# A change to a kernel

A Trainium2 kernel in raw Bass. Each change is traced through the code before it is run; then its result is given, and at the end why.

## The inputs

The reference program's inputs, by name, type and shape:

~~~text
x: float32 [10000, 768]
src: int32 [12500]
dst: int32 [12500]
L0_gnn_norm_g: float32 [768]
L0_gnn_norm_b: float32 [768]
L0_gnn_W1: float32 [768, 768]
L0_gnn_a_src1: float32 [4, 192]
L0_gnn_a_dst1: float32 [4, 192]
L0_gnn_b1: float32 [768]
L0_gnn_W2: float32 [768, 192]
L0_gnn_a_src2: float32 [2, 96]
L0_gnn_a_dst2: float32 [2, 96]
L0_gnn_b2: float32 [192]
L0_gnn_Wu: float32 [960, 768]
L0_gnn_bu: float32 [768]
L1_gnn_W_fc: float32 [64, 64]
L1_gnn_attn_l: float32 [12, 64]
L1_gnn_attn_r: float32 [12, 64]
L1_gnn_W_res: float32 [64, 64]
L2_gnn_W: float32 [768, 768]
L2_gnn_b: float32 [768]
L3_gnn_W1: float32 [768, 768]
L3_gnn_b1: float32 [768]
L3_gnn_W2: float32 [768, 768]
L3_gnn_b2: float32 [768]
~~~

## The kernel

This version passes the check below. Parts that the changes do not touch are left out, as marked.

~~~python
import concourse.bass as bass
from concourse import mybir
from concourse.alu_op_type import AluOpType as ALU
from contextlib import ExitStack
F32 = mybir.dt.float32
F32R = mybir.dt.float32r
BF16 = mybir.dt.bfloat16
I32 = mybir.dt.int32
ACT = mybir.ActivationFunctionType
AX = mybir.AxisListType
P = 128
N = 10000
E = 12500
D = 768
NT = (N + P - 1) // P
LAST_ROWS = N - (NT - 1) * P
GROUP = 4
NC = -(-E // (P * GROUP)) * GROUP
# ... lines 19 to 21 left out
EP, EC = 125, 100
FAR = 20000
# ... lines 24 to 26 left out
KC = D // P
HALF = D // 2
H_MAX = 12
AGG_W = D + H_MAX
# ... lines 31 to 33 left out
SC = SG * GROUP
# ... lines 35 to 43 stand in the diff
    def __init__(self, sem, per):
        self.sem, self.per = sem, per
# ... lines 46 to 49 left out
    def link(self, eng, ins):
        self.n += 1
        ins.then_inc(self.sem, 1)
        eng.wait_ge(self.sem, self.base + self.n)
# ... lines 54 to 59 left out
    def sem(name):
        held.append(nc.alloc_semaphore(prefix + name))
        return held[-1]
# ... lines 63 to 96 left out
def build(nc, a, out):
    dram = lambda name, shape, dt=F32: nc.dram_tensor(name, shape, dt, kind="Internal").ap()
    packed = dram("packed", ((NC + 2) * P, 2))
    agg = dram("agg", (N, AGG_W))
    h1 = dram("h1", (N, C1))
    sc1 = dram("sc1", (N, 10))
    h2 = dram("h2", (N, HX))
    out2 = dram("out2", (N, 192))
    u = dram("u", (N, CU))
# ... lines 106 to 111 stand in the diff
        def sb(name, shape, dt=F32):
            return ctx.enter_context(nc.sbuf_tensor(name, shape, dt))
        g = {
# ... lines 115 to 122 left out
            "one_i": sb("one_i", [P, NT], I32), "sq": sb("sq", [P, NT]),
# ... lines 124 to 126 left out
            "cont_f": sb("cont_f", [NC, P]), "cont_b": sb("cont_b", [NC, P]),
# ... lines 128 to 134 stand in the diff
            g["rows_x"] = mid_sb("rows_x", [P, SC, D + 25])
# ... lines 136 to 151 left out
    def to(self, t):
        while self.t < t:
            self.step(self.t)
            self.t += 1
def rest_groups(eng, g, body):
    total = eng.value_load(g["total_i"][0:1, 0:1], min_val=0, max_val=E)
    with eng.If(total > SG * GROUP * P):
        with eng.Fori(0, (NG - SG) // 2) as k:
# ... lines 160 to 166 stand in the diff
        def overlay(name, *makers):
# ... lines 168 to 174 left out
        sem = semaphores(nc, ctx, "fr_")
# ... lines 176 to 183 left out
        scrap = sb("scrap", [P, 1])
        const = sb("const", [P, C1])
# ... lines 186 to 190 left out
        (w1_hi, w1_lo), (ring, kept_rows, stage) = overlay(
            "a",
            lambda s: (s("w1_hi", [P, KC, C1], F32R), s("w1_lo", [P, KC, C1], F32R)),
            lambda s: (lambda r: (r[:, 0:GROUP * 2 * C1].rearrange("p (c k f) -> p c k f", c=GROUP, k=2),
                                  r[:, 0:SC * 2 * HX].rearrange("p (c k f) -> p c k f", c=SC, k=2),
                                  s("stage", [P, GROUP, 2, HX])))(s("rows", [P, SC * 2 * HX])))
# ... lines 197 to 203 stand in the diff
            return s("w1t", [96, 8, D]), s("w2x", [96, 8, HB]), s("att2", [96, 2, 192]), early
# ... lines 205 to 217 left out
        def late_tiles(s):
            return {n: s(n, shape, dt) for n, shape, dt in (
# ... lines 220 to 244 stand in the diff
        pa = ctx.enter_context(nc.psum_tensor("fr_pa", [P, 512], F32))
        pb = ctx.enter_context(nc.psum_tensor("fr_pb", [P, 512], F32))
        HALF1 = C1 // 2
# ... lines 248 to 250 left out
        built, turned, hi_done, split_done = sem("built"), sem("turned"), sem("hi_done"), sem("split_done")
# ... lines 252 to 259 stand in the diff
                                                                  sem("wu_rounded"), sem("wu_ready"))
        up_made, up_const = sem("up_made"), sem("up_const")
        edges_in, consts, pads, padded, counted, offset, ranks = (sem("edges_in"), sem("consts"), sem("pads"), sem("padded"),
                                                                  sem("counted"), sem("offset"), sem("ranks"))
        packs, slots, hots, hist, deg_done, deg_root, node_done, sc_stored = (
            sem("packs"), sem("slots"), sem("hots"), sem("hist"), sem("deg_done"), sem("deg_root"), sem("node_done"), sem("sc_stored"))
# ... lines 266 to 268 left out
        counted2, offset2, ranked2, turned2, ranks2, slots2, packs2 = (sem("counted2"), sem("offset2"), sem("ranked2"), sem("turned2"),
# ... lines 270 to 276 stand in the diff
                self.scored, self.up, self.edges, self.edges_up = sem(tag + "scored"), sem(tag + "up"), sem(tag + "edges"), sem(tag + "edges_up")
# ... lines 278 to 292 left out
        @block.sync
# ... lines 294 to 311 stand in the diff
                    sp.wait_ge(built if t - UNROLL < NT else turned, t - UNROLL + 1)
                sp.dma_start(ins[0:n, slot, :], tile_rows(a["x"], tile_of(t))).then_inc(loaded[slot], 16)
            def store(t):
                slot, n = t % UNROLL, rows_of(tile_of(t))
                if t < NT:
                    sp.wait_ge(out_ready, 2 * t + 2)
                    sp.dma_start(tile_rows(h1, t), outs[0:n, slot, :]).then_inc(stored[slot], 16)
# ... lines 319 to 363 left out
            sp.wait_ge(packs, 16 * EC)
            sp.dma_start(pt["sd_r"][:, :, :], packed[P:P + NC * P, :].rearrange("(c j) w -> c j w", j=P)).then_inc(reloaded, 16)
            sp.dma_start(pt["prv"][:, :], packed.rearrange("(c j) w -> c j w", j=P)[0:NC, P - 1, 1:2],
                         allow_slow_non_contiguous=True).then_inc(reloaded, 16)
            sp.dma_start(pt["nxt"][:, :], packed.rearrange("(c j) w -> c j w", j=P)[2:NC + 2, 0, 1:2],
                         allow_slow_non_contiguous=True).then_inc(reloaded, 16)
# ... lines 370 to 375 stand in the diff
            sp.dma_start(pt["nxt"][:, :], packed2.rearrange("(c j) w -> c j w", j=P)[2:NC + 2, 0, 1:2],
# ... lines 377 to 383 left out
        def _(pool):
# ... lines 385 to 401 left out
                                    fill=1.0, base=-(P - 1), pattern=[[0, 1]], channel_multiplier=1).then_inc(consts, 1)
# ... lines 403 to 408 stand in the diff
            pool.wait_ge(padded, 16)
            pool.wait_ge(ranks, 1)
            bound = pool.to_reg((NC + 2) * P - 1)
            def place(first, turn):
                if first:
                    pool.wait_ge(packs, turn * (16 * GROUP))
                nc.gpsimd.tensor_copy(pt["ix4"][:, :], pt["rank_i"][:, bass.ds(turn * GROUP, GROUP)]).then_inc(slots, 1)
# ... lines 416 to 418 left out
                for j in range(GROUP):
                    nc.gpsimd.indirect_dma_start(packed, bass.IndirectOffsetOnAxis(ap=pt["ix4"][:, j:j + 1], axis=0),
                                                 pt["rec4"][:, j, :], None, bounds_check=bound,
                                                 oob_is_err=False).then_inc(packs, 16)
            place(False, 0)
            with pool.Fori(1, EC // GROUP) as i:
# ... lines 425 to 443 stand in the diff
                nc.gpsimd.indirect_dma_start(dest, None, table, bass.IndirectOffsetOnAxis(ap=index, axis=0),
                                             bounds_check=N - 1, oob_is_err=False).then_inc(done, inc)
# ... lines 446 to 481 left out
            def put(l, c, table, wide):
                pool.wait_ge(l.kept, c + 1)
                nc.gpsimd.indirect_dma_start(table, bass.IndirectOffsetOnAxis(ap=g["put_i"][:, c:c + 1], axis=0),
                                             gt["sums"][:, c % GROUP, 0:wide], None,
                                             bounds_check=N - 1, oob_is_err=False).then_inc(l.put[c % GROUP], 16)
            def sum_rest(l, table, rows, into, wide):
                def body(r):
# ... lines 489 to 494 left out
                    for j in range(GROUP):
                        pool.wait_ge(l.r_kept, r * GROUP + (j + 1))
                        take_wait(nc, g, gt["scr"][:, 3 + j:4 + j])
                        nc.gpsimd.indirect_dma_start(into, bass.IndirectOffsetOnAxis(ap=gt["ixr"][:, 2, j:j + 1], axis=0),
                                                     gt["sums"][:, j, 0:wide], None,
                                                     bounds_check=N - 1, oob_is_err=False).then_inc(l.r_put, 16)
# ... lines 501 to 529 left out
        def _(dve):
            v, n = nc.vector, [0]
            def link(made):
                n[0] += 1
                made.then_inc(dve_self, 1)
                dve.wait_ge(dve_self, n[0])
# ... lines 536 to 538 left out
            link(v.tensor_copy(pt["rec"][:, :, 0], pt["s_i"][:, :]))
            link(v.tensor_copy(pt["rec"][:, :, 1], pt["d_i"][:, :]))
            link(v.tensor_tensor(pt["diff"][:, :], pt["rec"][:, :, 0], pt["rec"][:, :, 1], ALU.not_equal))
            link(v.tensor_tensor(pt["same"][:, :], pt["rec"][:, :, 0], pt["rec"][:, :, 1], ALU.is_equal))
            v.tensor_tensor_scan(pt["rank"][:, :], pt["diff"][:, :], pt["zero"][:, :], 0.0, ALU.add, ALU.add).then_inc(counted, 1)
            link(v.tensor_scalar(pt["hi_i"][:, :], pt["d_i"][:, :], 7, None, ALU.arith_shift_right))
            link(v.tensor_scalar(pt["lo_i"][:, :], pt["d_i"][:, :], P - 1, None, ALU.bitwise_and))
            link(v.tensor_copy(pt["hi_f"][:, :], pt["hi_i"][:, :]))
            link(v.tensor_copy(pt["lo_f"][:, :], pt["lo_i"][:, :]))
            dve.wait_ge(offset, 1)
            link(v.tensor_scalar(pt["rank"][:, :], pt["rank"][:, :], pb[0:EP, 0:1], float(P - 1 - FAR), ALU.add, ALU.add))
            link(v.tensor_tensor(pt["rank"][:, :], pt["rank"][:, :], pt["diff"][:, :], ALU.mult))
# ... lines 551 to 584 stand in the diff
                if t >= 2:
# ... lines 586 to 612 left out
            def step(t):
# ... lines 614 to 618 left out
                if t < T:
# ... lines 620 to 641 stand in the diff
            dve.wait_ge(hist, EC // HC)
            v.tensor_scalar(pt["deg"][:, :], pa[:, 0:NT], 1.0, None, ALU.add).then_inc(deg_done, 1)
            link(v.tensor_copy(g["own"][:, :], pa[:, NT:2 * NT]))
            link(v.tensor_scalar(g["own1"][:, :], g["own"][:, :], 1.0, None, ALU.add))
            link(v.tensor_scalar(g["has_own"][:, :], g["own"][:, :], 1.0, None, ALU.min))
            link(v.tensor_tensor(g["has_in"][:, :], pt["deg"][:, :], g["own1"][:, :], ALU.subtract))
            link(v.tensor_scalar(g["has_in"][:, :], g["has_in"][:, :], 1.0, None, ALU.min))
# ... lines 649 to 665 stand in the diff
            link(v.tensor_copy(sc_o[:, :, 8], g["own"][:, :]))
# ... lines 667 to 675 left out
            link(v.tensor_copy(pt["dst_c"][:, :], pb[:, 128:128 + NC]))
# ... lines 677 to 715 left out
            link(v.tensor_scalar(pt["tmp_c"][:, :], pt["dst_c"][:, :], -float(FAR), None, ALU.add))
            link(v.tensor_tensor(pt["tmp_c"][:, :], pt["tmp_c"][:, :], g["last_c"][:, :], ALU.mult))
            link(v.tensor_scalar(pt["tmp_c"][:, :], pt["tmp_c"][:, :], float(FAR), None, ALU.add))
            v.tensor_copy(g["put_i"][:, :], pt["tmp_c"][:, :]).then_inc(lists_done, 1)
# ... lines 720 to 729 left out
            link(v.tensor_tensor_scan(pt["rank2"][:, :], multi[:, :], pt["c2f"][:, :], 0.0, ALU.add, ALU.add))
            v.tensor_copy(pt["tot2"][:, :], pt["rank2"][:, P - 1:P]).then_inc(counted2, 1)
            link(v.tensor_copy(pt["rec2"][:, :, 0], g["src_i"][:, 0:NC]))
            link(v.tensor_copy(pt["rec2"][:, :, 1], pt["dst_c"][:, :]))
            bg.to(AT_R2 + 1)
            dve.wait_ge(offset2, 1)
            link(v.tensor_scalar(pt["rank2"][:, :], pt["rank2"][:, :], pb[0:NC, 0:1], float(P - 1 - FAR), ALU.add, ALU.add))
            link(v.tensor_tensor(pt["rank2"][:, :], pt["rank2"][:, :], multi[:, :], ALU.mult))
            link(v.tensor_copy(g["total2_i"][:, :], pb[:, 1:2]))
# ... lines 739 to 744 stand in the diff
            vb = pt["vb"]
            for r in range(3):
                bg.to(AT_V + 2 * r + 1)
                dve.wait_ge(v_made, r + 1)
                v.tensor_copy(vb[:, :, :].rearrange("p k c -> p (k c)")[:, 512 * r:512 * r + 512], pa[:, :]).then_inc(v_read, 1)
# ... lines 750 to 754 left out
                link(v.tensor_tensor(wu[:, s, s * P:(s + 1) * P], wu[:, s, s * P:(s + 1) * P], g["ident"][:, :], ALU.add))
# ... lines 756 to 770 left out
            for s in range(KC):
                bg.to(AT_LO + s + 1)
                dve.wait_ge(wu_rounded, s + 1)
                v.tensor_tensor(wu_lo[:, s, :], wu[:, s, :], wu_hi[:, s, :].bitcast(F32), ALU.subtract).then_inc(wu_ready, 1)
# ... lines 775 to 777 left out
            v.memset(scrap[:, :], 0.0).then_inc(up_made, 1)
            bg.to(AT_L2)
            dve.wait_ge(reloaded2, 48)
# ... lines 781 to 786 stand in the diff
            link(v.tensor_copy(pt["s2b"][:, 0:P - 1], pt["s2f"][:, 1:P]))
            link(v.tensor_tensor(pt["c2f"][:, :], dst, pt["prv"][:, :].to_broadcast([NC, P]), ALU.is_equal))
# ... lines 789 to 803 left out
            link(v.tensor_tensor(pt["tmp_c"][:, :], pt["tmp_c"][:, :], pb[:, 400:400 + NC], ALU.mult))
            link(v.tensor_scalar(pt["tmp_c"][:, :], pt["tmp_c"][:, :], float(FAR), None, ALU.add))
# ... lines 806 to 947 left out
# ... lines 948 to 966 stand in the diff
                nc.scalar.activation(root[:, s2, :], mv[:, s2, 1:2], ACT.Sqrt, bias=g["eps"][:, 0:1]).then_inc(rooted, 1)
            def normalise(t):
# ... lines 969 to 971 left out
                if t >= 2:
                    act.wait_ge(turned, t - 1)
# ... lines 974 to 980 left out
            def copy_out(t):
# ... lines 982 to 984 left out
                nc.scalar.activation(outs[:, slot, :].rearrange("p (a f) -> p a f", a=2), prods[t % 2][:, :, 0:HALF1],
                                     ACT.Copy).then_inc(prod_read, 1)
            def step(t):
# ... lines 988 to 991 left out
# ... lines 992 to 997 stand in the diff
            nc.scalar.activation(g["sq"][:, :], pt["deg"][:, :], ACT.Sqrt).then_inc(deg_root, 1)
            for s in range(KC):
                bg.to(AT_LO + s)
                act.wait_ge(wu_made, 1)
                nc.scalar.activation(wu_hi[:, s, :], pt["wu"][:, s, :], ACT.Copy).then_inc(wu_rounded, 1)
# ... lines 1003 to 1033 left out
        def _(pe):
            ident = g["ident"]
            pe.wait_ge(consts, 10)
            pe.wait_ge(counted, 1)
# ... lines 1038 to 1055 stand in the diff
                    for q in (2 * h, 2 * h + 1):
# ... lines 1057 to 1076 stand in the diff
                else:
# ... lines 1078 to 1100 left out
            def step(t):
                if t < T:
                    turn_over(t)
# ... lines 1104 to 1115 stand in the diff
            bg.to(AT_LISTS)
            pe.wait_ge(reloaded, 48)
            nc.tensor.transpose(pb[:, 0:NC], pt["sd_r"][:, :, 0], idn)
            nc.tensor.transpose(pb[:, 128:128 + NC], pt["sd_r"][:, :, 1], idn).then_inc(lists_up, 1)
# ... lines 1120 to 1125 left out
            nc.tensor.transpose(pb[:, 400:400 + NC], pt["is_last"][:, :], idn).then_inc(rows_up, 1)
# ... lines 1127 to 1129 left out
            nc.tensor.matmul(pb[0:NC, 0:1], pt["before"][0:NC, 0:NC], pt["tot2"][:, :], start=True, stop=True)
# ... lines 1131 to 1136 stand in the diff
                bg.to(AT_V + 2 * r)
# ... lines 1138 to 1151 left out
                made.then_inc(up_const, 1)
# ... lines 1153 to 1158 stand in the diff
            pe.wait_ge(rows_done2, 1)
            nc.tensor.matmul(pb[:, 200:200 + NC], pt["carry_r"][:, :].to_broadcast([NC, P]), idn, start=True, stop=True)
            nc.tensor.transpose(pb[:, 300:300 + NC], pt["end_r"][:, :], idn)
            nc.tensor.transpose(pb[:, 400:400 + NC], pt["is_last"][:, :], idn).then_inc(rows_up2, 1)
# ... lines 1163 to 1224 left out
def update_pass(nc, g, u, out2, x1, sc3):
    with ExitStack() as ctx:
        def sb(name, shape, dt=F32):
            return ctx.enter_context(nc.sbuf_tensor("up_" + name, shape, dt))
        sem = semaphores(nc, ctx, "up_")
# ... lines 1230 to 1233 left out
        part, scrap = sb("part", [P, 2, 24]), sb("scrap", [P, 1])
        stats, mv = sb("stats", [P, 2, 2, 6]), sb("mv", [P, 2, 2])
        root, rstd, shift = sb("root", [P, 2, 1]), sb("rstd", [P, 2, 1]), sb("shift", [P, 2, 1])
        turned_ps = ctx.enter_context(nc.psum_tensor("up_turned_ps", [P, 2, 512], F32))
        prods = [ctx.enter_context(nc.psum_tensor(f"up_prod{i}", [P, 2, 512], F32)) for i in range(2)]
# ... lines 1239 to 1242 left out
        padded, turned, copied, multiplied, prod_read = sem("padded"), sem("turned"), sem("copied"), sem("multiplied"), sem("prod_read")
# ... lines 1244 to 1350 left out
                    made = nc.tensor.transpose(turned_ps[:, slot % 2, k * P:(k + 1) * P], o2[:, slot, k * P:(k + 1) * P], g["ident"][:, :])
# ... lines 1352 to 1369 left out
def third_layer(nc, g, x1, sc3, agg):
# ... lines 1371 to 1373 left out
    with ExitStack() as ctx:
        def sb(name, shape, dt=F32):
            return ctx.enter_context(nc.sbuf_tensor("l1_" + name, shape, dt))
        sem = semaphores(nc, ctx, "l1_")
# ... lines 1378 to 1389 left out
        scrap = sb("scrap", [P, 1 + GROUP])
# ... lines 1391 to 1394 left out
        pa = ctx.enter_context(nc.psum_tensor("l1_pa", [P, 512], F32))
        pb = ctx.enter_context(nc.psum_tensor("l1_pb", [P, 512], F32))
# ... lines 1397 to 1421 left out
        ident = g["ident"]
# ... lines 1423 to 1466 left out
                nc.gpsimd.tensor_copy(ix[:, 2, :], g["put_i"][:, bass.ds(r * GROUP + SC, GROUP)]).then_inc(r_copied, 1)
# ... lines 1468 to 1480 left out
            def link(made):
                n[0] += 1
                made.then_inc(dve_self, 1)
                dve.wait_ge(dve_self, n[0])
# ... lines 1485 to 1757 left out
def multi_sum(nc, g, tag, table, weights, bias):
    with ExitStack() as ctx:
        def sb(name, shape, dt=F32):
            return ctx.enter_context(nc.sbuf_tensor(f"{tag}s_{name}", shape, dt))
        sem = semaphores(nc, ctx, f"{tag}s_")
        rows = sb("rows", [P, S2, D])
        scrap = sb("scrap", [P, 3])
# ... lines 1765 to 1767 left out
        w_st = sb("w_st", [P, KC, D])
# ... lines 1769 to 1879 left out
def heads_pass(nc, g, a, x1, agg, x2):
    H, F = 12, D
    with ExitStack() as ctx:
        def sb(name, shape, dt=F32):
            return ctx.enter_context(nc.sbuf_tensor("hds_" + name, shape, dt))
        sem = semaphores(nc, ctx, "hds_")
# ... lines 1886 to 1890 left out
        w_st = sb("w_st", [P, 2, P])
        stats, mv = sb("stats", [P, 2, 2, 6]), sb("mv", [P, 2, 2])
        root, rstd, shift = sb("root", [P, 2, 1]), sb("rstd", [P, 2, 1]), sb("shift", [P, 2, 1])
        scrap, scrap_p = sb("scrap", [P, 1]), sb("scrap_p", [P, 1])
        turned_ps = ctx.enter_context(nc.psum_tensor("hds_turned_ps", [P, 2 * KC, P], F32))
        prods = [ctx.enter_context(nc.psum_tensor(f"hds_prod{i}", [P, 2, 512], F32)) for i in range(2)]
# ... lines 1897 to 1901 left out
        turned, hi_done, multiplied, prod_read = sem("turned"), sem("hi_done"), sem("multiplied"), sem("prod_read")
# ... lines 1903 to 1957 left out
                v.scalar_tensor_tensor(own_w[:, slot % 2, :], more[:, slot, F:F + H], g["has_in"][:, bass.ds(t, 1)],
                                       g["has_own"][:, bass.ds(t, 1)].to_broadcast([P, H]), ALU.mult, ALU.add).then_inc(owned, 1)
# ... lines 1960 to 1962 left out
                v.scalar_tensor_tensor(x[:, s2, :], more[:, slot, 0:F], g["has_in"][:, bass.ds(t, 1)], x[:, s2, :],
                                       ALU.mult, ALU.add).then_inc(built, 1)
# ... lines 1965 to 2043 left out
                    nc.tensor.transpose(turned_ps[:, KC + s, :], row[:, slot, s * P:(s + 1) * P], g["ident"][:, :])
                pe.wait_ge(built, t + 1)
                for s in range(KC):
                    made = nc.tensor.transpose(turned_ps[:, s, :], x[:, slot % 2, s * P:(s + 1) * P], g["ident"][:, :])
# ... lines 2048 to 2065 left out
def conv_pass(nc, g, tag, table, out, res=None, last=False):
    with ExitStack() as ctx:
        def sb(name, shape, dt=F32):
            return ctx.enter_context(nc.sbuf_tensor(f"{tag}_{name}", shape, dt))
        sem = semaphores(nc, ctx, f"{tag}_")
# ... lines 2071 to 2080 left out
        scrap, scrap_p = sb("scrap", [P, 1]), sb("scrap_p", [P, 1])
        stats, mv = sb("stats", [P, 2, 2, 6]), sb("mv", [P, 2, 2])
        root, rstd, shift = sb("root", [P, 2, 1]), sb("rstd", [P, 2, 1]), sb("shift", [P, 2, 1])
        w_hi, w_lo, const = g["w_hi"], g["w_lo"], g["w_const"]
        turned_ps = ctx.enter_context(nc.psum_tensor(f"{tag}_turned_ps", [P, 8, P], F32))
        prods = [ctx.enter_context(nc.psum_tensor(f"{tag}_prod{i}", [P, 2, 512], F32)) for i in range(2)]
# ... lines 2087 to 2090 left out
        turned, hi_done, split_done = sem("turned"), sem("hi_done"), sem("split_done")
# ... lines 2092 to 2113 left out
                nc.gpsimd.tensor_copy(ix[:, slot:slot + 1], g["one_i"][:, bass.ds(t, 1)]).then_inc(indexed, 1)
# ... lines 2115 to 2126 left out
                v.scalar_tensor_tensor(x[:, s2, :], more[:, slot, :], g["has_in"][:, bass.ds(t, 1)], x[:, s2, :],
                                       ALU.mult, ALU.add).then_inc(built, 1)
# ... lines 2129 to 2233 left out
                    made = nc.tensor.transpose(turned_ps[:, s, :], x[:, slot % 2, s * P:(s + 1) * P], g["ident"][:, :])
# ... lines 2235 to 2269 left out
~~~

## The check

Each version is built for the chip and then run in the instruction-level simulator with its race detector on. The run must end, and the outputs must be finite and agree with the reference within bounds. A version can fail by a data race, a semaphore race, a deadlock, NaN or inf, wrong values, a read of memory that it has not written, or a refusal by the build. The simulator fills memory that was never written with NaN and refuses most reads of bytes that still belong to an earlier tile.

## Change 1, to the kernel above

~~~diff
--- before.py
+++ after.py
@@ -35,9 +35,9 @@
 HB, HX, HC = 198, 196, 10
 C1 = 4 * HB
 CU = D + 24
-AT_HIST, AT_NODE, AT_RELOAD, AT_LISTS = 4, 15, 26, 30
+AT_HIST, AT_NODE, AT_RELOAD, AT_LISTS = 4, 25, 29, 31
 AT_V, AT_LO, AT_OWN = 38, 60, 71
-AT_R2, AT_L2 = 35, 68
+AT_R2, AT_L2 = 36, 68
 AT_A, AT_B = 98, 138
 assert EP * EC == E and NT % UNROLL == 3
 class Count:
@@ -106,6 +106,7 @@
     x1 = dram("x1", (N, D + 25))
     sc3 = dram("sc3", (N, 25))
     packed2 = dram("packed2", ((NC + 2) * P, 2))
+    sources = dram("sources", (NT * P, 1))
     x2 = dram("x2", (2 * N, D))
     x3 = dram("x3", (2 * N, D))
     with ExitStack() as ctx:
@@ -128,7 +129,7 @@
             "row_f": sb("row_f", [H_MAX, NC]), "row_b": sb("row_b", [H_MAX, NC]),
             "w_up": sb("w_up", [P, 2, CU]), "v_sum": sb("v_sum", [P, 24]),
         }
-        first_layers(nc, g, a, packed, packed2, agg, h1, sc1, h2, out2, u, x2, x3)
+        first_layers(nc, g, a, packed, packed2, sources, agg, h1, sc1, h2, out2, u, x2, x3)
         with ExitStack() as mid:
             def mid_sb(name, shape, dt=F32):
                 return mid.enter_context(nc.sbuf_tensor(name, shape, dt))
@@ -160,7 +161,7 @@
             for j in (0, 1):
                 with eng.If(total > k * (2 * GROUP * P) + (SG + j) * GROUP * P):
                     body(k * 2 + j)
-def first_layers(nc, g, a, packed, packed2, agg, h1, sc1, h2, out2, u, x2, x3):
+def first_layers(nc, g, a, packed, packed2, sources, agg, h1, sc1, h2, out2, u, x2, x3):
     with ExitStack() as ctx:
         def sb(name, shape, dt=F32):
             return ctx.enter_context(nc.sbuf_tensor("fr_" + name, shape, dt))
@@ -197,7 +198,7 @@
         (w1, w_st), hots_, (wu_hi, wu_lo) = overlay(
             "b",
             lambda s: (s("w1", [P, KC, D]), s("w_st", [P, KC, C1])),
-            lambda s: {"lo_hot": s("lo_hot", [EP, 2, HC * P], BF16), "hi_hot": s("hi_hot", [EP, 2, HC * 4 * NT], BF16)},
+            lambda s: {"lo_hot": s("lo_hot", [EP, 2, HC * P], BF16), "hi_hot": s("hi_hot", [EP, 2, HC * 2 * NT], BF16)},
             lambda s: (s("wu_hi", [P, KC, CU], F32R), s("wu_lo", [P, KC, CU], F32R)))
         def setup_tiles(s):
             early = {n: s(n, [EP, EC], dt) for n, dt in (("s_i", I32), ("d_i", I32), ("hi_i", I32), ("lo_i", I32), ("zero", F32))}
@@ -220,25 +221,25 @@
                 ("wu", [P, KC, CU], F32), ("vb", [P, 2, D], F32), ("vx", [P, D], F32),
                 ("is_last", [NC, P], F32), ("end_r", [NC, P], F32), ("val", [NC, P], F32),
                 ("s2f", [NC, P], F32), ("s2b", [NC, P], F32), ("c2f", [NC, P], F32), ("c2b", [NC, P], F32), ("tot2", [NC, 1], F32),
-                ("rank2", [NC, P], F32), ("rec2", [P, NC, 2], F32), ("rank2_i", [P, NC], I32), ("ix2", [P, GROUP], I32),
+                ("rank2", [NC, P], F32), ("rec2", [P, NC, 2], F32), ("rank2_i", [P, NC], I32), ("ix2", [P, 2, GROUP], I32),
+                ("from_r", [P, NC], F32), ("fr2", [P, GROUP], F32),
                 ("rc2", [P, GROUP, 2], F32))}
         def prep_tiles(s):
             return {n: s(n, shape, dt) for n, shape, dt in (
-                ("hi_f", [EP, EC], F32), ("lo_f", [EP, EC], F32), ("src_hi", [EP, EC], F32), ("src_lo", [EP, EC], F32),
-                ("rec", [EP, EC, 2], F32),
+                ("hi_f", [EP, EC], F32), ("lo_f", [EP, EC], F32), ("rec", [EP, EC, 2], F32),
                 ("diff", [EP, EC], F32), ("same", [EP, EC], F32), ("rank", [EP, EC], F32),
                 ("rank_i", [EP, EC], I32), ("ix4", [EP, GROUP], I32), ("rec4", [EP, GROUP, 2], F32),
                 ("pad", [P, (NC + 2) * 2], F32),
                 ("dst_c", [P, NC], F32), ("sd_r", [NC, P, 2], F32), ("prv", [NC, 1], F32), ("nxt", [NC, 1], F32),
                 ("carry_r", [NC, 1], F32),
-                ("tmp_c", [P, NC], F32), ("deg", [P, NT], F32), ("node", [P, NT], F32), ("node_f", [P, NT], F32), ("one_f", [P, NT], F32), ("tmp_n", [P, NT], F32),
+                ("tmp_c", [P, NC], F32), ("deg", [P, NT], F32), ("node", [P, NT], F32), ("node_f", [P, NT], F32), ("one_r", [NT, P], F32),
                 ("all_f", [NC, 1], F32), ("all_b", [NC, 1], F32),
                 ("before", [P, P], F32), ("scr_p", [P, 8], F32))}
         (w1t, w2x, att2, early), pt, gt = overlay("c", setup_tiles, late_tiles, graph_tiles)
         pt.update(prep_tiles(sb))
         pt.update(early)
         pt.update(hots_)
-        b_col, g_col, b1_col = sb("b_col", [P, KC]), sb("g_col", [P, KC]), sb("b1_col", [96, 8])
+        b_col, g_col, b1_col, c_col = sb("b_col", [P, KC]), sb("g_col", [P, KC]), sb("b1_col", [96, 8]), sb("c_col", [96, 8])
         b2_col, w_fc, att_t = sb("b2_col", [P, 2]), sb("w_fc", [64, 64]), sb("att_t", [64, 2, 12])
         turned_ps = ctx.enter_context(nc.psum_tensor("fr_turned_ps", [P, 8, P], F32))
         prods = [ctx.enter_context(nc.psum_tensor(f"fr_prod{i}", [P, 2, 512], F32)) for i in range(2)]
@@ -252,8 +253,9 @@
         multiplied, prod_read, out_ready = sem("multiplied"), sem("prod_read"), sem("out_ready")
         spread, rooted, shifted = sem("spread"), sem("rooted"), sem("shifted")
         dve_self = sem("dve_self")
-        w1_in, w2_in, small_in, wu_in = sem("w1_in"), sem("w2_in"), sem("small_in"), sem("wu_in")
-        w1_turned, w1t_act, w1t_dve = sem("w1_turned"), sem("w1t_act"), sem("w1t_dve")
+        w1_in, w2_in, small_in, wu_in = [sem(f"w1_in{s}") for s in range(KC)], sem("w2_in"), sem("small_in"), sem("wu_in")
+        att1_in = sem("att1_in")
+        w1_turned, w1t_act, bias_ps, bias_read = sem("w1_turned"), sem("w1t_act"), sem("bias_ps"), sem("bias_read")
         w2_made, folded, st_act, st_dve = sem("w2_made"), sem("folded"), sem("st_act"), sem("st_dve")
         const_ps, const_read, w1_rounded, w1_ready = sem("const_ps"), sem("const_read"), sem("w1_rounded"), sem("w1_ready")
         up_zero, v_made, v_read, wu_made, wu_rounded, wu_ready = (sem("up_zero"), sem("v_made"), sem("v_read"), sem("wu_made"),
@@ -270,7 +272,7 @@
                                                                        sem("ranks2"), sem("slots2"), sem("packs2"))
         padded2, packs2_r, reloaded2, rows_done2, rows_up2, lists_up2 = (sem("padded2"), sem("packs2_r"), sem("reloaded2"),
                                                                          sem("rows_done2"), sem("rows_up2"), sem("lists_up2"))
-        placed2 = sem("placed2")
+        placed2, padded3, named, named_in = sem("placed2"), sem("padded3"), sem("named"), sem("named_in")
         class Layer:
             def __init__(self, tag):
                 self.zeroed, self.scores_in, self.fetched = sem(tag + "zeroed"), sem(tag + "scores_in"), sem(tag + "fetched")
@@ -294,18 +296,9 @@
         def _(sp):
             sp.dma_start(pt["s_i"][:, :], a["src"].rearrange("(p c) -> p c", p=EP)).then_inc(edges_in, 16)
             sp.dma_start(pt["d_i"][:, :], a["dst"].rearrange("(p c) -> p c", p=EP)).then_inc(edges_in, 16)
-            sp.dma_start(w1[:, :, :], a["L0_gnn_W1"].rearrange("(s p) c -> p s c", p=P)).then_inc(w1_in, 16)
             sp.dma_start(w2x[:, :, 0:192], a["L0_gnn_W2"].rearrange("(q p) c -> p q c", p=96)).then_inc(w2_in, 16)
-            sp.dma_start(att2[:, 0, :], a["L0_gnn_a_src2"].rearrange("h c -> (h c)").partition_broadcast(96)).then_inc(w2_in, 16)
-            sp.dma_start(att2[:, 1, :], a["L0_gnn_a_dst2"].rearrange("h c -> (h c)").partition_broadcast(96)).then_inc(w2_in, 16)
-            with nc.allow_non_contiguous_dma(reason="small transposed loads"):
-                for k, name in enumerate(("L0_gnn_a_src1", "L0_gnn_a_dst1")):
-                    for q in range(8):
-                        sp.dma_start(w2x[:, q, 196 + k:197 + k], a[name][q // 2, 96 * (q % 2):96 * (q % 2) + 96].rearrange("(p o) -> p o", o=1)
-                                     ).then_inc(w2_in, 16)
-                sp.dma_start(b_col[:, :], a["L0_gnn_norm_b"].rearrange("(s p) -> p s", p=P)).then_inc(small_in, 16)
-                sp.dma_start(g_col[:, :], a["L0_gnn_norm_g"].rearrange("(s p) -> p s", p=P)).then_inc(small_in, 16)
-                sp.dma_start(b1_col[:, :], a["L0_gnn_b1"].rearrange("(q p) -> p q", p=96)).then_inc(small_in, 16)
+            for s in range(KC):
+                sp.dma_start(w1[:, s, :], a["L0_gnn_W1"][s * P:(s + 1) * P, :]).then_inc(w1_in[s], 16)
             def load(t):
                 slot, n = t % UNROLL, rows_of(tile_of(t))
                 if t >= UNROLL:
@@ -370,6 +363,8 @@
             bg.to(AT_L2 - 3)
             sp.wait_ge(packs2, 16 * SC)
             sp.wait_ge(placed2, 1)
+            sp.wait_ge(named, 16 * SC)
+            sp.dma_start(pt["one_r"][:, :], sources.rearrange("(t p) w -> t (p w)", p=P)).then_inc(named_in, 16)
             sp.dma_start(pt["sd_r"][:, :, :], packed2[P:P + NC * P, :].rearrange("(c j) w -> c j w", j=P)).then_inc(reloaded2, 16)
             sp.dma_start(pt["prv"][:, :], packed2.rearrange("(c j) w -> c j w", j=P)[0:NC, P - 1, 1:2],
                          allow_slow_non_contiguous=True).then_inc(reloaded2, 16)
@@ -403,6 +398,7 @@
             pool.wait_ge(pads, 1)
             pool.dma_start(packed.rearrange("(p c) w -> p (c w)", p=P), pt["pad"][:, :]).then_inc(padded, 16)
             pool.dma_start(packed2.rearrange("(p c) w -> p (c w)", p=P), pt["pad"][:, :]).then_inc(padded2, 16)
+            pool.dma_start(sources.rearrange("(p c) w -> p (c w)", p=P), pt["pad"][:, 0:NT]).then_inc(padded3, 16)
             nc.gpsimd.memset(zrow[:, :], 0.0).then_inc(up_zero, 1)
             nc.gpsimd.memset(g["w_up"][:, :, :], 0.0).then_inc(up_zero, 1)
             nc.gpsimd.memset(b2_col[:, :], 0.0).then_inc(up_zero, 1)
@@ -425,19 +421,26 @@
                 place(True, i)
             pool.wait_ge(padded2, 16)
             pool.wait_ge(ranks2, 1)
+            pool.wait_ge(padded3, 16)
             for c in range(SC):
-                pool.wait_ge(turned, AT_R2 + 4 + c // 2)
+                pool.wait_ge(turned, AT_R2 + 4 + c)
+                nc.gpsimd.indirect_dma_start(sources, bass.IndirectOffsetOnAxis(ap=g["put_i"][:, c:c + 1], axis=0),
+                                             pt["from_r"][:, c:c + 1], None, bounds_check=N - 1, oob_is_err=False).then_inc(named, 16)
                 nc.gpsimd.indirect_dma_start(packed2, bass.IndirectOffsetOnAxis(ap=pt["rank2_i"][:, c:c + 1], axis=0),
                                              pt["rec2"][:, c, :], None, bounds_check=bound, oob_is_err=False).then_inc(packs2, 16)
             def place_rest(r):
-                nc.gpsimd.tensor_copy(pt["ix2"][:, :], pt["rank2_i"][:, bass.ds(r * GROUP + SC, GROUP)]).then_inc(slots2, 1)
+                nc.gpsimd.tensor_copy(pt["ix2"][:, 0, :], pt["rank2_i"][:, bass.ds(r * GROUP + SC, GROUP)]).then_inc(slots2, 1)
+                nc.gpsimd.tensor_copy(pt["ix2"][:, 1, :], g["put_i"][:, bass.ds(r * GROUP + SC, GROUP)]).then_inc(slots2, 1)
+                nc.gpsimd.tensor_copy(pt["fr2"][:, :], pt["from_r"][:, bass.ds(r * GROUP + SC, GROUP)]).then_inc(slots2, 1)
                 nc.gpsimd.tensor_copy(pt["rc2"][:, :, :], pt["rec2"][:, bass.ds(r * GROUP + SC, GROUP), :]).then_inc(slots2, 1)
-                pool.wait_ge(slots2, r * 2 + 2)
+                pool.wait_ge(slots2, r * 4 + 4)
                 take_wait(nc, g, pt["scr_p"][:, 3:4])
                 for j in range(GROUP):
-                    nc.gpsimd.indirect_dma_start(packed2, bass.IndirectOffsetOnAxis(ap=pt["ix2"][:, j:j + 1], axis=0),
+                    nc.gpsimd.indirect_dma_start(packed2, bass.IndirectOffsetOnAxis(ap=pt["ix2"][:, 0, j:j + 1], axis=0),
                                                  pt["rc2"][:, j, :], None, bounds_check=bound, oob_is_err=False).then_inc(packs2_r, 16)
-                pool.wait_ge(packs2_r, r * (16 * GROUP) + 16 * GROUP)
+                    nc.gpsimd.indirect_dma_start(sources, bass.IndirectOffsetOnAxis(ap=pt["ix2"][:, 1, j:j + 1], axis=0),
+                                                 pt["fr2"][:, j:j + 1], None, bounds_check=N - 1, oob_is_err=False).then_inc(packs2_r, 16)
+                pool.wait_ge(packs2_r, r * (32 * GROUP) + 32 * GROUP)
             rest_groups(pool, g, place_rest)
             nc.gpsimd.memset(pt["scr_p"][:, 4:5], 0.0).then_inc(placed2, 1)
             def rows_from(table, dest, index, done, inc=16):
@@ -551,34 +554,32 @@
             link(v.tensor_scalar(pt["rank"][:, :], pt["rank"][:, :], float(FAR), None, ALU.add))
             v.tensor_copy(pt["rank_i"][:, :], pt["rank"][:, :]).then_inc(ranks, 1)
             link(v.tensor_copy(g["total_i"][:, :], pb[:, 1:2]))
-            dve.wait_ge(w2_in, 16 * 19)
+            dve.wait_ge(w2_in, 16 * 3)
             scratch = outs[0:96, :, :].rearrange("p a f -> p (a f)")[:, 0:8 * 192].rearrange("p (q c) -> p q c", q=8)
             for k in range(2):
                 link(v.tensor_tensor(scratch, w2x[:, :, 0:192], att2[:, k:k + 1, :].to_broadcast([96, 8, 192]), ALU.mult))
                 for h in range(2):
                     link(v.tensor_reduce(w2x[:, :, 192 + 2 * k + h], scratch[:, :, h * 96:(h + 1) * 96], AX.X, ALU.add))
             v.memset(scrap[:, :], 0.0).then_inc(w2_made, 1)
-            link(v.tensor_scalar(pt["hi_i"][:, :], pt["s_i"][:, :], 7, None, ALU.arith_shift_right))
-            link(v.tensor_scalar(pt["lo_i"][:, :], pt["s_i"][:, :], P - 1, None, ALU.bitwise_and))
-            link(v.tensor_copy(pt["src_hi"][:, :], pt["hi_i"][:, :]))
-            link(v.tensor_copy(pt["src_lo"][:, :], pt["lo_i"][:, :]))
-            link(v.tensor_tensor(pt["src_hi"][:, :], pt["src_hi"][:, :], pt["diff"][:, :], ALU.mult))
-            link(v.tensor_tensor(pt["src_lo"][:, :], pt["src_lo"][:, :], pt["diff"][:, :], ALU.mult))
-            flat = [turned_ps[:, :, :].rearrange("p s c -> p (s c)"), prods[0][:, :, :].rearrange("p a f -> p (a f)")]
-            for q in range(1, 8, 2):
-                dve.wait_ge(w1_turned, q + 1)
-                v.tensor_copy(w1t[:, q, :], flat[1][0:96, 0:D]).then_inc(w1t_dve, 1)
-            for s in range(1, KC, 2):
-                dve.wait_ge(folded, s + 1)
-                v.tensor_copy(w_st[:, s, :].rearrange("p (a f) -> p a f", a=2), prods[s % 2][:, :, 0:HALF1]).then_inc(st_dve, 1)
-            dve.wait_ge(const_ps, 1)
-            link(v.tensor_copy(const[:, :].rearrange("p (a f) -> p a f", a=2), prods[0][:, :, 0:HALF1]))
-            v.memset(scrap[:, :], 0.0).then_inc(const_read, 1)
-            dve.wait_ge(small_in, 48)
-            for s in range(KC):
+            def fold_low(s):
                 dve.wait_ge(w1_rounded, s + 1)
                 v.scalar_tensor_tensor(w1_lo[:, s, :], w_st[:, s, :], g_col[:, s:s + 1], w1_hi[:, s, :].bitcast(F32),
                                        ALU.mult, ALU.subtract).then_inc(w1_ready, 1)
+            def fold_all():
+                dve.wait_ge(bias_ps, 1)
+                link(v.tensor_copy(c_col[:, :], pa[0:96, 400:408]))
+                v.memset(scrap[:, :], 0.0).then_inc(bias_read, 1)
+                dve.wait_ge(small_in, 48)
+                for s in range(1, KC, 2):
+                    dve.wait_ge(folded, s + 1)
+                    v.tensor_copy(w_st[:, s, :].rearrange("p (a f) -> p a f", a=2), prods[s % 2][:, :, 0:HALF1]).then_inc(st_dve, 1)
+                    fold_low(s - 1)
+                    fold_low(s)
+            def fold_const():
+                dve.wait_ge(const_ps, 1)
+                link(v.tensor_copy(const[:, 0:HALF1], pa[:, 0:HALF1]))
+                link(v.tensor_copy(const[:, HALF1:C1], pb[:, 0:HALF1]))
+                v.memset(scrap[:, :], 0.0).then_inc(const_read, 1)
             def stat(t):
                 s2, slot = t % 2, t % UNROLL
                 dve.wait_ge(loaded[slot], 16 * (t // UNROLL + 1))
@@ -620,22 +621,23 @@
                     low(t)
             stat(0)
             shift_of(0)
+            fold_all()
             bg = Steps(step)
+            bg.to(1)
+            fold_const()
             iota_p = g["iota"][0:EP, :].unsqueeze(1).to_broadcast([EP, HC, P])
             iota_t = g["iota"][0:EP, 0:NT].unsqueeze(1).to_broadcast([EP, HC, NT])
             for i in range(EC // HC):
-                bg.to(AT_HIST + i)
+                bg.to(AT_HIST + 2 * i)
                 if i >= 2:
                     dve.wait_ge(hist, i - 1)
                 cols = slice(i * HC, (i + 1) * HC)
                 lo3 = pt["lo_hot"][:, i % 2, :].rearrange("p (c j) -> p c j", c=HC)
-                hi4 = pt["hi_hot"][:, i % 2, :].rearrange("p (c k t) -> p c k t", c=HC, k=4)
+                hi4 = pt["hi_hot"][:, i % 2, :].rearrange("p (c k t) -> p c k t", c=HC, k=2)
                 v.tensor_tensor(lo3, pt["lo_f"][:, cols].unsqueeze(2).to_broadcast([EP, HC, P]), iota_p, ALU.is_equal).then_inc(hots, 1)
-                link(v.tensor_tensor(hi4[:, :, 0, :], pt["hi_f"][:, cols].unsqueeze(2).to_broadcast([EP, HC, NT]), iota_t, ALU.is_equal))
-                v.tensor_tensor(hi4[:, :, 2, :], hi4[:, :, 0, :], pt["src_hi"][:, cols].unsqueeze(2).to_broadcast([EP, HC, NT]),
-                                ALU.mult).then_inc(hots, 1)
-                v.tensor_tensor(hi4[:, :, 3, :], hi4[:, :, 0, :], pt["src_lo"][:, cols].unsqueeze(2).to_broadcast([EP, HC, NT]),
-                                ALU.mult).then_inc(hots, 1)
+                v.tensor_tensor(hi4[:, :, 0, :], pt["hi_f"][:, cols].unsqueeze(2).to_broadcast([EP, HC, NT]), iota_t, ALU.is_equal).then_inc(hots, 1)
+                bg.to(AT_HIST + 2 * i + 1)
+                dve.wait_ge(hots, 3 * i + 2)
                 v.tensor_tensor(hi4[:, :, 1, :], hi4[:, :, 0, :], pt["same"][:, cols].unsqueeze(2).to_broadcast([EP, HC, NT]),
                                 ALU.mult).then_inc(hots, 1)
             bg.to(AT_NODE)
@@ -649,17 +651,6 @@
             link(v.tensor_scalar(pt["node_f"][:, :], g["has_in"][:, :], -float(FAR), float(FAR), ALU.mult, ALU.add))
             link(v.tensor_tensor(pt["node_f"][:, :], pt["node_f"][:, :], pt["node"][:, :], ALU.add))
             link(v.tensor_copy(g["in_i"][:, :], pt["node_f"][:, :]))
-            link(v.tensor_tensor(pt["tmp_n"][:, :], pt["deg"][:, :], g["own1"][:, :], ALU.subtract))
-            link(v.tensor_scalar(pt["tmp_n"][:, :], pt["tmp_n"][:, :], 1.0, None, ALU.is_equal))
-            link(v.scalar_tensor_tensor(pt["one_f"][:, :], pa[:, 2 * NT:3 * NT], float(P), pt["node"][:, :], ALU.mult, ALU.subtract))
-            link(v.tensor_tensor(pt["one_f"][:, :], pa[:, 3 * NT:4 * NT], pt["one_f"][:, :], ALU.add))
-            link(v.tensor_scalar(pt["one_f"][:, :], pt["one_f"][:, :], -float(N), None, ALU.add))
-            link(v.tensor_tensor(pt["one_f"][:, :], pt["one_f"][:, :], pt["tmp_n"][:, :], ALU.mult))
-            link(v.tensor_tensor(pt["one_f"][:, :], pt["one_f"][:, :], pt["node"][:, :], ALU.add))
-            link(v.tensor_scalar(pt["one_f"][:, :], pt["one_f"][:, :], float(N - FAR), None, ALU.add))
-            link(v.tensor_tensor(pt["one_f"][:, :], pt["one_f"][:, :], g["has_in"][:, :], ALU.mult))
-            link(v.tensor_scalar(pt["one_f"][:, :], pt["one_f"][:, :], float(FAR), None, ALU.add))
-            link(v.tensor_copy(g["one_i"][:, :], pt["one_f"][:, :]))
             bg.to(AT_NODE + 1)
             dve.wait_ge(deg_root, 1)
             link(v.reciprocal(g["dinv"][:, :], g["sq"][:, :]))
@@ -739,6 +730,10 @@
             v.tensor_scalar(pt["rank2"][:, :], pt["rank2"][:, :], float(FAR), None, ALU.add).then_inc(ranked2, 1)
             bg.to(AT_R2 + 2)
             dve.wait_ge(turned2, 1)
+            link(v.tensor_scalar(pt["from_r"][:, :], pt["dst_c"][:, :], float(N), None, ALU.add))
+            link(v.tensor_tensor(pt["from_r"][:, :], pt["from_r"][:, :], pt["rec2"][:, :, 0], ALU.subtract))
+            link(v.tensor_tensor(pt["from_r"][:, :], pt["from_r"][:, :], pb[:, 256:256 + NC], ALU.mult))
+            link(v.tensor_tensor(pt["from_r"][:, :], pt["from_r"][:, :], pt["rec2"][:, :, 0], ALU.add))
             v.tensor_copy(pt["rank2_i"][:, :], pb[:, 128:128 + NC]).then_inc(ranks2, 1)
             dve.wait_ge(ranks2, 1)
             dve.wait_ge(wu_in, 16 * 9)
@@ -781,6 +776,7 @@
             dve.wait_ge(lists_up2, 1)
             link(v.tensor_copy(g["src2_i"][:, :], pb[:, 0:NC]))
             link(v.tensor_scalar(pt["tmp_c"][:, :], pb[:, 128:128 + NC], float(N - FAR), None, ALU.add))
+            link(v.tensor_copy(g["one_i"][:, :], pb[:, 256:256 + NT]))
             link(v.memset(pt["s2f"][:, :], 0.0))
             link(v.tensor_tensor(pt["s2f"][:, 1:P], sd_r[:, 1:P, 1], sd_r[:, 0:P - 1, 1], ALU.is_equal))
             link(v.memset(pt["s2b"][:, :], 0.0))
@@ -948,19 +944,33 @@
             bg.to(T + 4)
         @block.scalar
         def _(act):
-            flat = turned_ps[:, :, :].rearrange("p s c -> p (s c)")
-            for q in range(0, 8, 2):
-                act.wait_ge(w1_turned, q + 1)
-                nc.scalar.activation(w1t[:, q, :], flat[0:96, 0:D], ACT.Copy).then_inc(w1t_act, 1)
-            for s in range(0, KC, 2):
-                act.wait_ge(folded, s + 1)
-                nc.scalar.activation(w_st[:, s, :].rearrange("p (a f) -> p a f", a=2), prods[s % 2][:, :, 0:HALF1],
-                                     ACT.Copy).then_inc(st_act, 1)
-            act.wait_ge(small_in, 48)
-            act.wait_ge(st_act, KC // 2)
-            act.wait_ge(st_dve, KC // 2)
+            act.dma_start(att2[:, 0, :], a["L0_gnn_a_src2"].rearrange("h c -> (h c)").partition_broadcast(96)).then_inc(w2_in, 16)
+            act.dma_start(att2[:, 1, :], a["L0_gnn_a_dst2"].rearrange("h c -> (h c)").partition_broadcast(96)).then_inc(w2_in, 16)
+            with nc.allow_non_contiguous_dma(reason="small transposed loads"):
+                act.dma_start(b_col[:, :], a["L0_gnn_norm_b"].rearrange("(s p) -> p s", p=P)).then_inc(small_in, 16)
+                act.dma_start(g_col[:, :], a["L0_gnn_norm_g"].rearrange("(s p) -> p s", p=P)).then_inc(small_in, 16)
+                act.dma_start(b1_col[:, :], a["L0_gnn_b1"].rearrange("(q p) -> p q", p=96)).then_inc(small_in, 16)
+                for k, name in enumerate(("L0_gnn_a_src1", "L0_gnn_a_dst1")):
+                    for q in range(8):
+                        act.dma_start(w2x[:, q, 196 + k:197 + k], a[name][q // 2, 96 * (q % 2):96 * (q % 2) + 96].rearrange("(p o) -> p o", o=1)
+                                      ).then_inc(att1_in, 16)
             for s in range(KC):
+                act.wait_ge(w1_turned, s + 1)
+                nc.scalar.activation(w1t[:, :, s * P:(s + 1) * P], (turned_ps[:, :, :], prods[0][:, :, :].rearrange("p a (b c) -> p (a b) c", b=4))[s % 2][0:96],
+                                     ACT.Copy).then_inc(w1t_act, 1)
+            def fold_high(s):
+                act.wait_ge(st_dve if s % 2 else st_act, s // 2 + 1)
                 nc.scalar.activation(w1_hi[:, s, :], w_st[:, s, :], ACT.Copy, scale=g_col[:, s:s + 1]).then_inc(w1_rounded, 1)
+            def fold_all():
+                act.wait_ge(small_in, 48)
+                for s in range(0, KC, 2):
+                    act.wait_ge(folded, s + 1)
+                    nc.scalar.activation(w_st[:, s, :].rearrange("p (a f) -> p a f", a=2), prods[s % 2][:, :, 0:HALF1],
+                                         ACT.Copy).then_inc(st_act, 1)
+                    if s:
+                        fold_high(s - 1)
+                    fold_high(s)
+                fold_high(KC - 1)
             def root_of(t):
                 s2 = t % 2
                 act.wait_ge(spread, t + 1)
@@ -992,6 +1002,7 @@
                 if NT <= t - 2 < T:
                     copy_out(t - 2)
             normalise(0)
+            fold_all()
             bg = Steps(step)
             bg.to(AT_NODE + 1)
             act.wait_ge(deg_done, 1)
@@ -1038,18 +1049,24 @@
             last_rank = pt["rank"][:, EC - 1:EC]
             nc.tensor.matmul(pb[0:EP, 0:1], pt["before"][0:EP, 0:EP], last_rank, start=True, stop=True)
             nc.tensor.matmul(pb[:, 1:2], g["ones"][0:EP, :], last_rank, start=True, stop=True).then_inc(offset, 1)
-            flat = [turned_ps[:, :, :].rearrange("p s c -> p (s c)"), prods[0][:, :, :].rearrange("p a f -> p (a f)")]
-            pe.wait_ge(w1_in, 16)
+            for s in range(KC):
+                pe.wait_ge(w1_in[s], 16)
+                if s >= 2:
+                    pe.wait_ge(w1t_act, s - 1)
+                flat = (turned_ps[:, :, :], prods[0][:, :, :].rearrange("p a (b c) -> p (a b) c", b=4))[s % 2]
+                for q in range(8):
+                    made = nc.tensor.transpose(flat[0:96, q, :], w1[:, s, 96 * q:96 * q + 96], ident[:, :])
+                made.then_inc(w1_turned, 1)
+            pe.wait_ge(small_in, 48)
             for q in range(8):
-                if q >= 2:
-                    pe.wait_ge((w1t_act, w1t_dve)[q % 2], q // 2)
                 for s in range(KC):
-                    made = nc.tensor.transpose(flat[q % 2][0:96, s * P:(s + 1) * P], w1[:, s, 96 * q:96 * q + 96], ident[:, :])
-                made.then_inc(w1_turned, 1)
+                    made = nc.tensor.matmul(pa[0:96, 400 + q:401 + q], w1[:, s, 96 * q:96 * q + 96], b_col[:, s:s + 1],
+                                            start=(s == 0), stop=(s == KC - 1), skip_group_check=True)
+            made.then_inc(bias_ps, 1)
             pe.wait_ge(w2_made, 1)
-            pe.wait_ge(w1t_act, 4)
-            pe.wait_ge(w1t_dve, 4)
-            for s in range(KC):
+            pe.wait_ge(att1_in, 16 * 16)
+            pe.wait_ge(w1t_act, KC)
+            def fold(s):
                 if s >= 2:
                     pe.wait_ge((st_act, st_dve)[s % 2], s // 2)
                 for h in range(4):
@@ -1057,20 +1074,18 @@
                         made = nc.tensor.matmul(prods[s % 2][:, h // 2, HB * (h % 2):HB * (h % 2) + HB], w1t[:, q, s * P:(s + 1) * P],
                                                 w2x[:, q, :], start=(q == 2 * h), stop=(q == 2 * h + 1))
                 made.then_inc(folded, 1)
-            pe.wait_ge(st_act, KC // 2)
-            pe.wait_ge(st_dve, KC // 2)
-            pe.wait_ge(small_in, 48)
-            for half in range(2):
-                for s in range(KC):
-                    made = nc.tensor.matmul(prods[0][:, half, 0:HALF1], b_col[:, s:s + 1].to_broadcast([P, P]),
-                                            w_st[:, s, half * HALF1:(half + 1) * HALF1], start=(s == 0),
-                                            stop=(s == KC - 1 and half == 1), skip_group_check=True)
-                if half == 0:
-                    for q in range(8):
-                        made = nc.tensor.matmul(prods[0][:, 0, 0:HX], b1_col[:, q:q + 1].to_broadcast([96, P]), w2x[:, q, 0:HX],
-                                                start=False, stop=(q == 7), skip_group_check=True)
-            made.then_inc(const_ps, 1)
-            pe.wait_ge(const_read, 1)
+            def fold_const():
+                pe.wait_ge(bias_read, 1)
+                pe.wait_ge(ranks, 1)
+                for h in range(4):
+                    for q in (2 * h, 2 * h + 1):
+                        made = nc.tensor.matmul((pa, pb)[h // 2][:, HB * (h % 2):HB * (h % 2) + HB], c_col[:, q:q + 1].to_broadcast([96, P]),
+                                                w2x[:, q, :], start=(q == 2 * h), stop=(q == 2 * h + 1 and h > 0), skip_group_check=True)
+                    if h == 0:
+                        for q in range(8):
+                            made = nc.tensor.matmul(pa[:, 0:HX], b1_col[:, q:q + 1].to_broadcast([96, P]), w2x[:, q, 0:HX],
+                                                    start=False, stop=(q == 7), skip_group_check=True)
+                made.then_inc(const_ps, 1)
             def turn_over(t):
                 if t < NT:
                     pe.wait_ge(built, t + 1)
@@ -1104,12 +1119,18 @@
                 if 0 <= t - 1 < T:
                     multiply(t - 1)
             bg = Steps(step)
+            for s in range(KC):
+                fold(s)
+            pe.wait_ge(st_act, KC // 2)
+            pe.wait_ge(st_dve, KC // 2)
+            bg.to(1)
+            fold_const()
             for i in range(EC // HC):
-                bg.to(AT_HIST + i + 1)
-                pe.wait_ge(hots, 4 * (i + 1))
+                bg.to(AT_HIST + 2 * i + 2)
+                pe.wait_ge(hots, 3 * (i + 1))
                 for c in range(HC):
-                    made = nc.tensor.matmul(pa[:, 0:4 * NT], pt["lo_hot"][:, i % 2, c * P:(c + 1) * P],
-                                            pt["hi_hot"][:, i % 2, c * 4 * NT:(c + 1) * 4 * NT],
+                    made = nc.tensor.matmul(pa[:, 0:2 * NT], pt["lo_hot"][:, i % 2, c * P:(c + 1) * P],
+                                            pt["hi_hot"][:, i % 2, c * 2 * NT:(c + 1) * 2 * NT],
                                             start=(i == 0 and c == 0), stop=(i == EC // HC - 1 and c == HC - 1), skip_group_check=True)
                 made.then_inc(hist, 1)
             idn = ident[0:NC, 0:NC]
@@ -1131,6 +1152,7 @@
             nc.tensor.matmul(pb[:, 1:2], g["ones"][0:NC, :], pt["tot2"][:, :], start=True, stop=True).then_inc(offset2, 1)
             bg.to(AT_R2 + 2)
             pe.wait_ge(ranked2, 1)
+            nc.tensor.transpose(pb[:, 256:256 + NC], pt["s2f"][:, :], idn)
             nc.tensor.transpose(pb[:, 128:128 + NC], pt["rank2"][:, :], idn).then_inc(turned2, 1)
             pe.wait_ge(wu_in, 16 * 9)
             for r in range(3):
@@ -1153,6 +1175,8 @@
             bg.to(AT_L2)
             pe.wait_ge(up_made, 2)
             pe.wait_ge(reloaded2, 48)
+            pe.wait_ge(named_in, 16)
+            nc.tensor.transpose(pb[:, 256:256 + NT], pt["one_r"][:, :], ident[0:NT, 0:NT])
             nc.tensor.transpose(pb[:, 0:NC], pt["sd_r"][:, :, 0], idn)
             nc.tensor.transpose(pb[:, 128:128 + NC], pt["sd_r"][:, :, 1], idn).then_inc(lists_up2, 1)
             bg.to(AT_L2 + 2)
~~~

### Trace

1. The hunks, in order.
- Schedule: AT_NODE 25, AT_RELOAD 29, AT_LISTS 31, AT_R2 36.
- New DRAM `sources` (NT*P = 10112 rows), passed to `first_layers`.
- `hi_hot` shrinks to k=2. `ix2` becomes [P,2,GROUP]. New tiles are `from_r`, `fr2`, `one_r` and `c_col`; `src_hi`, `src_lo`, `one_f` and `tmp_n` go.
- Semaphores: `w1_in` per s, `att1_in`, `bias_ps`, `bias_read`, `padded3`, `named`, `named_in`.
- SP: `w1` is loaded per s; the small loads move to ACT; `one_r` is loaded from `sources`.
- POOL: pads `sources` and scatters `from_r` into it; the counts in `place_rest` change.
- DVE: `w2_in` 48, `fold_all`, `fold_const` (reads `pa`, `pb`), three `hots` per trip, `from_r`, `one_i` from `pb`.
- ACT: new DMAs, all `w1t` copies, `fold_high`.
- PE: transposes per s, bias into `pa[0:96, 400:408]`, `fold_const` into `pa`/`pb`, histogram into `pa[:, 0:158]`, two new transposes into `pb`.

2. Load counts. `w2_in` gets one SP DMA and two ACT DMAs, 48 in all, and DVE waits for `16 * 3`. `small_in` gets three DMAs and every waiter asks for 48. `att1_in` gets 2×8 DMAs, 256, matched by `16 * 16`. Each `w1_in[s]` gets one DMA. All of these are full totals.

3. Transposes of `w1`. Even s writes `turned_ps`, odd s writes `prods[0]` viewed as [P,8,128]. For s=2 PE waits for `w1t_act >= 1` (the copy of s=0), and for s=5 it waits for `>= 4` (the copy of s=3). `fold(0)` writes `prods[0]` after `w1t_act >= KC`, so both buffers are free by then.

4. Bias in `pa`. Each q opens with `start=(s == 0)` and finishes its six matmuls before the next q opens. Clearing the bits leaves earlier columns' data intact. DVE reads after `bias_ps`. PE's `fold_const` waits for `bias_read` before it writes `pa` again, which closes that pair.

5. Folds. `fold(2)` waits for `st_act >= 1` and `fold(3)` for `st_dve >= 1`. ACT runs: copy 0, `fold_high(0)`, copy 2, `fold_high(1)` (`st_dve >= 1`), `fold_high(2)`, copy 4, `fold_high(3)`, `fold_high(4)`, `fold_high(5)`.
- `w1_rounded` therefore counts s in order 0..5, which fits `s + 1` in `fold_low`.
- DVE blocks in `fold_low(1)` until ACT has done copy 2. That needs `fold(2)`, which needs only `st_act >= 1`.
- `fold_low(3)` needs copy 4, hence `fold(4)` with `st_act >= 2`.
No cycle arises. `w_st[:, s]` for odd s is read by `fold_low(s)` behind `w1_rounded`, which itself followed `st_dve`.

6. Could `fold_const` on PE overwrite `pb` while DVE still reads it? DVE has two early reads of `pb`: `pb[0:EP, 0:1]` before `ranks`, and `link(v.tensor_copy(g["total_i"][:, :], pb[:, 1:2]))` after it. `pe.wait_ge(ranks, 1)` covers only the first. The second is linked and precedes the memset that raises `w2_made`, and PE holds `pe.wait_ge(w2_made, 1)` earlier. Both reads are ordered.

7. Accumulation in `fold_const`. h=0 writes columns 0:198 from q=0,1, then the `b1_col` matmuls add onto 0:196 with the bits set. h=1 opens at columns 198:396 after h=0 is finished. h=2 and h=3 do the same in `pb`. HALF1 = 396, so the full range that DVE copies has been written.

8. The removed line `pe.wait_ge(const_read, 1)`. No printed hunk restores it. `const` now sits in `pa` and `pb`, and DVE reads it as `link(v.tensor_copy(const[:, 0:HALF1], pa[:, 0:HALF1]))`. The next PE write of `pa` is histogram trip 0, into `pa[:, 0:2 * NT]`. Is it ordered after that read?
- DVE's order is `bg.to(1)`, `fold_const()` (both copies linked, so complete), `bg.to(4)`, then the three `hots` increments.
- PE waits for `hots >= 3` before trip 0.
The chain runs through DVE's own order and `hots`, so the dropped wait is replaced. Later writes of `pb` follow the histogram on PE. The waits of whichever engine reads `const` lie in lines left out.

9. Histogram counts. Trip i raises `hots` to 3i+1, 3i+2 and 3i+3. `dve.wait_ge(hots, 3 * i + 2)` guards the read of `hi4[:, :, 0, :]`: 2 for i=0, 29 for i=9. PE waits for 3, ..., 30.
- Slot reuse at i=2 waits for `hist >= 1` after DVE steps 0..7, while PE issues trip 0 after its steps 0..5.
- PE's trip i needs DVE past step 4+2i, and PE stands at step 5+2i. The old code had PE at AT_HIST+i+1 against DVE at AT_HIST+i; now it is 6+2i against 5+2i, the same lead of one.
- The last trip falls at PE `bg.to(24)`, ahead of DVE's AT_NODE of 25.

10. `from_r` on DVE. PE writes `pb[:, 256:356]` and `pb[:, 128:228]`, with `turned2` on the later instruction. The Trainium skill (PSUM — Partial Sum Buffer) states that matmuls start and complete in program order, so both have landed. `s2f` [100,128] transposes to [128,100], legal with `idn`. Its first writer and its meaning (whether it is `multi`) are in lines left out. DVE later runs `link(v.memset(pt["s2f"]...` after `lists_up2`, which PE raises after this read. The four ops are linked and precede `ranks2`, which POOL waits for. `put_i` was written earlier on DVE (`lists_done`), so `ranks2` covers it too.

11. Scatters into `sources`. The padding comes from `pad[:, 0:NT]` after `pads`, and `padded3 >= 16` precedes the first scatter. `put_i` is `dst_c` where `last_c` is set and FAR elsewhere. FAR = 20000 exceeds `bounds_check=N - 1` and is dropped. In `place_rest`, four copies per round give `r * 4 + 4`, and eight DMAs give 128 per round, equal to `32 * GROUP`. The next round's copies wait behind that total.

12. Reload. SP waits for `named >= 16 * SC`, the full count, and for `placed2`, which follows the last `packs2_r` wait. Does the slower pacing stall? POOL's last scatter needs `turned >= 40 + SC - 1`, and SP blocks at step 65. SG is left out, so SC cannot be formed. SP has issued loads through step 64, so a bound near 65 is reachable only if SC is about 26 or less. The bound used to be 39 + (SC-1)//2, and the printed lines do not decide the new one. `rows_x` of [P, SC, 793] fp32 costs 3172 bytes per chunk, which points to a modest SC.

13. `one_i`. PE transposes `one_r` [79,128] into `pb[:, 256:335]` after `named_in` and `up_made >= 2`. DVE's `from_r` reads of that range precede its `up_made` memset. `lists_up2` comes on a later transpose. DVE's copy to `one_i` is linked and precedes `rows_done2`, which guards PE's write of `pb[:, 200:300]`. The only printed reader of `one_i` is `conv_pass`, a later phase. The values are dst+N for multi-edge nodes, src for single-edge nodes, and the pad elsewhere. This matches the old formula if `s2f` is the multi flag and the pad is FAR, neither of which is printed.

14. Overlays. `w1_hi` and `w1` now live until about step 1. The first `lo_hot` write comes after DVE's `fold_low(5)` and several linked ops, and after PE's bias reads of `w1` (`bias_ps`). `from_r` and `fr2` join the late tiles of overlay "c" and are written at step 38. They add about 420 bytes to the late tiles, while `src_hi`, `src_lo`, `one_f` and `tmp_n` go, so space is no concern.

15. Weighing. No printed line yields a certain fault. The possible ones, in order, are a race in the unseen step bodies from the later folds, a stall from the `turned` pacing (step 12), and wrong `one_i` values (step 13). The riskiest new access is the histogram's write of `pa` over the `const` data with `const_read` no longer awaited on PE. It is closed by `pe.wait_ge(hots, 3 * (i + 1))` behind DVE's linked copies. The version is expected to pass.

Verdict before the run: it passes the check (chance of passing: 66 in 100).

### Result

The version passed the check. It also gave the right result on a Trainium2 chip.

## Why change 1 passed

A near version failed with a data race:

~~~text
PsumBankConflict: PSUM bank conflict (core 0): DVE READ(fr_pb) and the earlier PE WRITE(fr_pb) both use PSUM bank 7, partitions 0-31, and nothing orders them: the earlier instruction is PE instruction #3124 and engine DVE is only synchronized with PE instructions through #3123.
Prior Instruction I-11067 :  PE Matmult wait:S[fr_named_in]>=16 out=[dt.float32@fr_pb_set+256:[[512, 128], [1, 79]]] in=[dt.float32@ident_set:[[128, 79], [1, 79]], dt.float32@fr_one_r_set:[[128, 79], [1, 128]]] start_tensor_calc=True stop_tensor_calc=True is_transpose=True tile_size=(128, 128) tile_position=(0, 0)  update:S[fr_named_up]++1
[cut]
~~~

From that version to this one:

~~~diff
--- before.py
+++ after.py
@@ -273,5 +273,5 @@
         padded2, packs2_r, reloaded2, rows_done2, rows_up2, lists_up2 = (sem("padded2"), sem("packs2_r"), sem("reloaded2"),
                                                                          sem("rows_done2"), sem("rows_up2"), sem("lists_up2"))
-        placed2, padded3, named, named_in, named_up = sem("placed2"), sem("padded3"), sem("named"), sem("named_in"), sem("named_up")
+        placed2, padded3, named, named_in = sem("placed2"), sem("padded3"), sem("named"), sem("named_in")
         class Layer:
             def __init__(self, tag):
@@ -777,5 +777,4 @@
             link(v.tensor_copy(g["src2_i"][:, :], pb[:, 0:NC]))
             link(v.tensor_scalar(pt["tmp_c"][:, :], pb[:, 128:128 + NC], float(N - FAR), None, ALU.add))
-            dve.wait_ge(named_up, 1)
             link(v.tensor_copy(g["one_i"][:, :], pb[:, 256:256 + NT]))
             link(v.memset(pt["s2f"][:, :], 0.0))
@@ -1177,8 +1176,8 @@
             pe.wait_ge(up_made, 2)
             pe.wait_ge(reloaded2, 48)
+            pe.wait_ge(named_in, 16)
+            nc.tensor.transpose(pb[:, 256:256 + NT], pt["one_r"][:, :], ident[0:NT, 0:NT])
             nc.tensor.transpose(pb[:, 0:NC], pt["sd_r"][:, :, 0], idn)
             nc.tensor.transpose(pb[:, 128:128 + NC], pt["sd_r"][:, :, 1], idn).then_inc(lists_up2, 1)
-            pe.wait_ge(named_in, 16)
-            nc.tensor.transpose(pb[:, 256:256 + NT], pt["one_r"][:, :], ident[0:NT, 0:NT]).then_inc(named_up, 1)
             bg.to(AT_L2 + 2)
             pe.wait_ge(rows_done2, 1)
~~~

The tightest place is the new transpose `nc.tensor.transpose(pb[:, 256:256 + NT], pt["one_r"][:, :], ident[0:NT, 0:NT])`. `pb` is [P, 512] fp32, which is 2 KiB a partition and so one bank. The Trainium skill (PSUM — Partial Sum Buffer) states the deciding rule: two engines on one bank × quadrant at once collide even on disjoint columns, so PSUM is guarded by bank. It also states that matmuls complete in program order.

This version issues the transpose ahead of the two `sd_r` transposes, the last of which carries `.then_inc(lists_up2, 1)`. `dve.wait_ge(lists_up2, 1)` therefore covers all three writes before DVE reads `pb`.

The near version issued it after `lists_up2`, under its own `named_up`. DVE waited on `named_up` only before the `one_i` copy, so its reads of `pb[:, 0:NC]` and `pb[:, 128:128 + NC]` were unordered against the write to columns 256:335. The message names that write (`wait:S[fr_named_in]>=16`, `fr_pb_set+256`, 79 columns, PE #3124, bank 7) and says DVE was synchronized only through #3123, likely the `lists_up2` transpose. The DVE instruction is cut from the message; it is likely one of those two reads. No run of the near version on a chip is shown.

The trace in hindsight. Step 13 held the deciding line, "`lists_up2` comes on a later transpose", but argued by column range and did not test `pb` as one bank. Step 15 ranked the histogram's write of `pa` riskiest instead.

Step 14 is false twice:
- "`w1_hi` and `w1` now live until about step 1": `w1_hi` is only being written then, by `fold_high`, and it lies in overlay "a". The earlier tiles that share "b" with `lo_hot` are `w1` and `w_st`.
- "`from_r` and `fr2` ... are written at step 38": POOL writes `fr2` in `place_rest`, after `turned >= 39 + SC`.

Steps 8, 10, 12 and 13 rested on left-out lines (readers of `const`, `s2f`, SC, the pad value). The result settles the pacing stall and the `one_i` values for the check's inputs.

To carry over. When a change adds a TensorE write into free columns of a PSUM bank that VectorE already reads, check that every read of that bank in the quadrants written, not only the read of the new columns, either is ordered after that write (for example by a wait on a semaphore raised by that write or by a later TensorE matmul, directly or through another engine's wait), or is ordered to finish before the write starts.
